# A change to a kernel

A Trainium2 kernel in raw Bass for eight cores. Each change is traced through the code before it is run; then its result is given, and at the end why.

## The inputs

From the reference program:

~~~python
kernel_name = 'mk_sandwich_d1_jaxref_r8_0d72cb'
_drawn_inputs = setup_inputs
def setup_inputs(seed: int=0):
    np.random.seed(seed)
    _w = jnp.asarray
    def _L0_attn_setup():
        import jax, jax.numpy as jnp
        import numpy as np
        HEADS = 16
        DIM_HEAD = 64
        key = jax.random.key(seed)
        ks = jax.random.split(key, 5)
        b, n, dim = (4, 256, 128)
        return {'x': jax.random.normal(ks[0], (b, n, dim), dtype=jnp.float32), 'Wq': jax.random.normal(ks[1], (dim, HEADS * DIM_HEAD), dtype=jnp.float32) * dim ** (-0.5), 'Wkv': jax.random.normal(ks[2], (dim, DIM_HEAD), dtype=jnp.float32) * dim ** (-0.5), 'null_kv': jax.random.normal(ks[3], (DIM_HEAD,), dtype=jnp.float32), 'Wout': jax.random.normal(ks[4], (HEADS * DIM_HEAD, dim), dtype=jnp.float32) * (HEADS * DIM_HEAD) ** (-0.5)}
    _L0_attn_in = _L0_attn_setup()
    def _L0_ffn_setup():
        import jax, jax.numpy as jnp
        import numpy as np
        DIM = 128
        HIDDEN = 512
        E = 8
        K = 2
        def _ffn_hidden(h, multiple_of=32):
            h = int(2 * h / 3)
            return multiple_of * ((h + multiple_of - 1) // multiple_of)
        EXP_HID = _ffn_hidden(HIDDEN)
        SH_HID = _ffn_hidden(HIDDEN // 2)
        def _swiglu(t, a, b, c):
            return jax.nn.silu(t @ a) * (t @ c) @ b
        key = jax.random.key(seed)
        ks = jax.random.split(key, 8)
        def xavier(k, shape, fan_in, fan_out):
            lim = np.sqrt(6.0 / (fan_in + fan_out)).astype(np.float32)
            return jax.random.uniform(k, shape, jnp.float32, -lim, lim)
        return {'x': jax.random.normal(ks[0], (2, 256, DIM), jnp.float32), 'gate_w': xavier(ks[1], (E, DIM), DIM, E), 'w1': xavier(ks[2], (E, DIM, EXP_HID), DIM, EXP_HID), 'w2': xavier(ks[3], (E, EXP_HID, DIM), EXP_HID, DIM), 'w3': xavier(ks[4], (E, DIM, EXP_HID), DIM, EXP_HID), 'sw1': xavier(ks[5], (DIM, SH_HID), DIM, SH_HID), 'sw2': xavier(ks[6], (SH_HID, DIM), SH_HID, DIM), 'sw3': xavier(ks[7], (DIM, SH_HID), DIM, SH_HID)}
    _L0_ffn_in = _L0_ffn_setup()
    _d = {'L0_attn_x': _L0_attn_in['x'], 'L0_attn_Wq': _L0_attn_in['Wq'], 'L0_attn_Wkv': _L0_attn_in['Wkv'], 'L0_attn_null_kv': _L0_attn_in['null_kv'], 'L0_attn_Wout': _L0_attn_in['Wout'], 'L0_ffn_gate_w': _L0_ffn_in['gate_w'], 'L0_ffn_w1': _L0_ffn_in['w1'], 'L0_ffn_w2': _L0_ffn_in['w2'], 'L0_ffn_w3': _L0_ffn_in['w3'], 'L0_ffn_sw1': _L0_ffn_in['sw1'], 'L0_ffn_sw2': _L0_ffn_in['sw2'], 'L0_ffn_sw3': _L0_ffn_in['sw3']}
    _x0 = _d['L0_attn_x']
    _d['L0_attn_x'] = jax.random.normal(jax.random.fold_in(jax.random.key(seed), 1), (2, 1024, 128), dtype=_x0.dtype)
    del _x0
    return _d
def setup_inputs(seed=0):
    import zlib
    import numpy as np
    out = dict(_drawn_inputs(seed))
    spreads = {}
    factors = {}
    for name, (base, spread) in spreads.items():
        noise = np.random.default_rng([zlib.crc32(name.encode()), seed]).standard_normal(out[name].shape)
        drawn = base * np.exp(spread * noise) if base else spread * noise
        out[name] = jnp.asarray(drawn.astype(out[name].dtype))
    for name, factor in factors.items():
        out[name] = (out[name] * factor).astype(out[name].dtype)
    return out
~~~

## The kernel

This version passes the check below. Parts that the changes do not touch are left out, as marked.

~~~python
from contextlib import ExitStack
import numpy as np
import concourse.bass as bass
from concourse import mybir
F32 = mybir.dt.float32
F32R = mybir.dt.float32r
BF16 = mybir.dt.bfloat16
ALU = mybir.AluOpType
ACT = mybir.ActivationFunctionType
AX_X = mybir.AxisListType.X
CORES = 8
P = 128
CH = 512
EPS = 1e-5
MASKED = -1.0e38
LOWEST = -3.0e38
def pieces_of_hidden(experts, hid, shared_hid):
    shared = [(c, min(P, shared_hid - c), None) for c in range(0, shared_hid, P)]
    pieces = shared[:1]
    owners = []
    for c in range(0, experts * hid, P):
        owner = (c // hid, (c + P - 1) // hid)
        if owner[0] != owner[1] or owner not in owners:
            owners.append(owner)
        pieces.append((shared_hid + c, P, len(owners) - 1))
    return pieces + shared[1:]
def wide_parts(p, dh, experts, tiles, heads, group):
    def spans(sizes):
        ends = np.cumsum(sizes)
        return [(int(e) - n, int(e)) for e, n in zip(ends, sizes)]
    return spans([p, 2 * dh, experts, 1, tiles]), spans([p, heads * group, 3 * p + 2, heads * tiles])
def gate_patterns(experts, hid):
    patterns = []
    for c in range(0, experts * hid, P):
        owner = (c + np.arange(P)) // hid
        if owner[0] != owner[-1] or not patterns or patterns[-1][-1] != owner[0] or patterns[-1][0] != owner[0]:
            patterns.append(owner)
    return patterns
def sandwich_layer(nc, x_own, x_keys, wq, wide_f, wide_b, wout, w_up, sw2, w2, select, out):
    TOK, D = x_own.shape
    N = x_keys.shape[0]
    DH = 64
    HEADS = wq.shape[1] // DH
    QH = 4
    QUADS = HEADS // QH
    PAIRS = HEADS // 2
    KB = N // P
    STRIDE = N // TOK
    TB = TOK // P
    GQ = P // QH
    E = select.shape[0] - DH
    UNITS_UP = w_up.shape[2]
    SHID = sw2.shape[0]
    HID = w2.shape[0] // E
    K_SCALE = float(DH) ** -0.5
    assert D == P and DH == 64 and N == 2 * CH and TB == 2 and GQ * KB == TOK and KB == 8
    PIECES = pieces_of_hidden(E, HID, SHID)
    NPC = len(PIECES)
    SHARED = [i for i, (_, _, gate) in enumerate(PIECES) if gate is None]
    gated = {i: n for n, i in enumerate(i for i in range(NPC) if i not in SHARED)}
    GATES = select.shape[1]
    COLS = QH * TOK
    HALF = COLS // 2
    ORDER = [[0], [1, 7], [2, 6], [3, 5], [4]]
    BLOCKED = [[(0, 0), (1, 0), (3, 0)], [(2, 0)], [(0, 1), (1, 1)], [(2, 1), (3, 1)], [(4, 1), (6, 1)],
# ... lines 66 to 75 left out
    S, NPB, QB = len(steps), 3, 3
    start.append(S)
    LQ = start[QUADS - 1]
    WEIGH_AT = [(0,), (), (1, 2), (), (3, 4)]
    BLOCK_STEPS = 2
    def total(parts):
        return sum(QH * (t1 - t0) for _, t0, t1 in parts)
    def others(s):
        return [part for part in steps[s][1] if part[0]]
    def first_tile_of(s):
        q, end = steps[s][0], steps[s][1][0][2]
        return next(i for i in range(start[q], start[q + 1]) if steps[i][1][0][0] == 0 and steps[i][1][0][2] == end)
    def edge_groups(s):
        q = steps[s][0]
        if s == start[q + 1] - 1:
            return (KB // 2, KB) if q == QUADS - 1 else (0, KB)
        return (0, KB // 2) if s == LQ + BLOCK_STEPS - 1 else None
# ... lines 93 to 111 left out
    U = len(units)
    SLOTS = 1 + max(u[3] for u in units)
    MB = 3
    FIRST_FILL = {1: ["max"] * 3, 2: ["max"] * 5, 3: ["max"] * 5 + ["q"], 4: ["max"] * 1, 5: ["mt"]}
    WARM = (24, 3, 3, 8)
    FILL = {0: ["max"] * 4, 1: ["max"] * 4 + ["q"], 2: ["max"] * 5, 3: ["max", "den", "mt"], 4: []}
# ... lines 118 to 121 left out
        for pos, kinds in (FILL if q else FIRST_FILL).items():
# ... lines 123 to 135 left out
    HALF_UNITS, TURN_AT = sum(u[0] < KB // 2 for u in units), 7
# ... lines 137 to 139 left out
        for pos, made in sorted(fill_of(q).items()):
# ... lines 141 to 143 left out
    KEYS_AT_A_TIME = ((0, KB // 4), (KB // 4, KB // 2), (KB // 2, KB))
    NORM_ENGINE = ["dve", "dve", "act", "dve"] * 2
    NORM_NO = [NORM_ENGINE[:t + 1].count(engine) for t, engine in enumerate(NORM_ENGINE)]
    NCHUNK = 8
    CW = UNITS_UP // NCHUNK
    assert CW * NCHUNK == UNITS_UP
    with ExitStack() as ctx:
        def sb(name, shape, dt=F32):
            return ctx.enter_context(nc.sbuf_tensor(name, shape, dt))
        def sem(name):
            return ctx.enter_context(nc.semaphore(name))
# ... lines 155 to 172 left out
        q_split = sb("q_split", [P, QB, COLS], F32R)
        q_hi = sb("q_hi", [P, 2, COLS], F32R)
# ... lines 175 to 195 left out
        NRAW = 4
        wu_raw = sb("wu_raw", [P, NRAW, 2, CW])
        wu_hi, wu_lo = sb("wu_hi", [P, 2, UNITS_UP], F32R), sb("wu_lo", [P, 2, UNITS_UP], F32R)
        down_w = sb("down_w", [P, NPC, D])
# ... lines 200 to 202 left out
        BEHIND = min(NPC - 1, early_pieces.shape[1] - NPC)
        assert BEHIND + keys_pieces.shape[1] >= NPC and all(rows == P for _, rows, _ in PIECES[:-1])
        def down_low_part(i0, i1):
            return early_pieces[:, NPC + i0:NPC + i1, :] if i1 <= BEHIND else keys_pieces[:, i0 - BEHIND:i1 - BEHIND, :]
        NH, NHS = NPB * COLS // TOK, 2 * COLS // TOK
        hidden_hi, hidden_lo = [part[:, 0:2].rearrange("p q (c n) -> p (q c) n", n=TOK) for part in (q_hi, q_split)]
        down_sb = sb("down_sb", [P, TOK])
        silu_sb = xk_sb[:].rearrange("p t d -> p (t d)")[:, 0:3 * TOK].rearrange("p (i n) -> p i n", n=TOK)
        hidden = probs[:].rearrange("p s (c n) -> p (s c) n", n=TOK)
        result = sb("result", [P, TB, D])
        scores = ctx.enter_context(nc.psum_tensor("scores", [P, 2, 2, CH], F32))
        o_ps = ctx.enter_context(nc.psum_tensor("o_ps", [P, CH], F32))
        misc = ctx.enter_context(nc.psum_tensor("misc", [P, MB, CH], F32))
# ... lines 216 to 222 left out
        var_ready, sqrt_done, norm_done = sem("var_ready"), sem("sqrt_done"), sem("norm_done")
        rstd_ready, shift_ready, norm_act = sem("rstd_ready"), sem("shift_ready"), sem("norm_act")
        wout_centered, squared = sem("wout_centered"), sem("squared")
        x1_ready, x1_done = sem("x1_ready"), sem("x1_done")
        x_summed, mean_ready = sem("x_summed"), sem("mean_ready")
        eps_ready, tables_set = sem("eps_ready"), sem("tables_set")
        turned, t_high, t_low = sem("turned"), sem("t_high"), sem("t_low")
        consts_ready, weights_high, weights_low = sem("consts_ready"), sem("weights_high"), sem("weights_low")
        kv_filled, kv_high, kv_copied, kv_low = sem("kv_filled"), sem("kv_high"), sem("kv_copied"), sem("kv_low")
        v_turned, v_copied = sem("v_turned"), sem("v_copied")
        minus_ready, q_left = sem("minus_ready"), sem("q_left")
        q_filled, q_high, q_copied, q_low = sem("q_filled"), sem("q_high"), sem("q_copied"), sem("q_low")
        unit_filled, unit_max, m_ready = sem("unit_filled"), sem("unit_max"), sem("m_ready")
        mt_filled, rows_ready, rows_cleared = sem("mt_filled"), sem("rows_ready"), sem("rows_cleared")
        scores_ready, probs_ready, edge_ready = sem("scores_ready"), sem("probs_ready"), sem("edge_ready")
        av_done, o_copied, summed, sums_ready = sem("av_done"), sem("o_copied"), sem("summed"), sem("sums_ready")
        den_filled, den_turned, inv_small = sem("den_filled"), sem("den_turned"), sem("inv_small")
        inv_ready, o_done, proj_filled = sem("inv_ready"), sem("o_done"), sem("proj_filled")
        up_high, up_low = sem("up_high"), sem("up_low")
        logits_filled, logits_shifted, exp_done = sem("logits_filled"), sem("logits_shifted"), sem("exp_done")
        comb_ready, comb_turned, comb_high, comb_low = (sem("comb_ready"), sem("comb_turned"), sem("comb_high"),
                                                        sem("comb_low"))
        wide_filled, wide_copied = sem("wide_filled"), sem("wide_copied")
        down_high, down_low, hidden_high, hidden_low = (sem("down_high"), sem("down_low"), sem("hidden_high"),
                                                        sem("hidden_low"))
# ... lines 248 to 252 left out
        KV_BANKS, V_BANKS = (scores[:, 1, 1, :], o_ps[:]), (o_ps[:], scores[0:KB, 1, 1, 0:DH])
        O_LAST, DEN_LAST = [misc[:, use_no[kind, QUADS - 1, i] % MB, :] for kind, i in (("o", 1), ("den", 0))]
        O_BANKS = (o_ps[:], O_LAST)
        PROJ_BANKS = (misc[:, use_no["proj", QUADS - 1, 0] % MB, :], scores[:, 0, 0, :])
        TURN_BANKS = [scores[:, 1, t, 0:P] for t in range(TB)]
        LOGIT_BANK, WIDE_BANKS = DEN_LAST, (PROJ_BANKS[0], O_LAST)
        DOWN_BANK = o_ps[:, 0:TOK]
        END_BANKS = (DEN_LAST[:, 0:D], PROJ_BANKS[0][:, 0:D])
        def step_cols(s):
            return scores[:, s % 2, :, :].rearrange("p b n -> p (b n)")
        def query_bank(q):
            return misc[:, use_no["q", q, 0] % MB, :] if q else scores[:, 1, 0, :]
        def queries_of(part, q, odd):
            return part[:, q % QB, :].rearrange("p (g r a n) -> p r a g n", g=KB, r=2, n=GQ)[:, odd]
        def rounded_queries(q):
            return q_split if q else q_hi
        def pairs_of(bank):
            return bank.rearrange("p (a g n) -> p a g n", a=QH // 2, g=KB)
        def parity_of(part, odd):
            return part.rearrange("p (g r n) -> p g r n", r=2, n=GQ * QH // 2)[:, :, odd]
        def own_tokens(part):
            return part.rearrange("p (k n) -> p k n", k=KB)[:, :, 0:GQ]
        def up_bank(i):
            bank = O_LAST
            if i != UP_BANKS:
                n = i - (i > UP_BANKS)
                bank = scores[:, n // 2 % 2, n % 2, :]
            return bank.rearrange("p (m n) -> p m n", m=2)
        def chunk(c):
            return slice(c * CW, (c + 1) * CW)
        HIGH_AT = {1: (0, 1), 3: (2,), 4: (3,), 7: (4,), 9: (5,), 12: (6,), 14: (7,)}
        LOW_ON_POOL = {3: 2, 5: 3, 8: 4, 10: 5}
        LOW_FIRST = 2
        COPY_AT = 2
        UP_BANKS, WIDEN_AT = 4, 6
        FIRST_AT = (9, 10)
        LAG, SEL_AT = 10, 5
        SPLIT_LAG, SPLIT_END, CLOSING = 7, 3, 6
        split_at = {}
        for j in range(NPC):
            lag = SPLIT_LAG - max(0, min(SPLIT_LAG - SPLIT_END, (j - CLOSING) // 2))
            split_at.setdefault(min(j + lag, NPC), []).append(j)
        DOWN_CUT = [(0, BEHIND), (BEHIND, 2 * BEHIND), (2 * BEHIND, NPC - 1), (NPC - 1, NPC)]
        DOWN_AT = {LQ - 4: (0,), LQ - 2: (1,), LQ - 1: (2, 3)}
        QW = QH * DH
        def chunks_for(i):
            c0, rows, _ = PIECES[i]
            return (c0 + rows - 1) // CW + 1
        def tiles_of(engine, tiles=range(KB)):
            return [t for t in tiles if NORM_ENGINE[t] == engine]
        def add_up(eng, s):
            q = steps[s][0]
            eng.wait_ge(probs_ready, s + 1)
            eng.wait_ge(av_done, first_tile_of(s) + 1)
            off, n = 0, sums_after[s] - len(others(s))
            for kb, t0, t1 in others(s):
                w = QH * (t1 - t0)
                eng.wait_ge(summed, n) if n else None
                acc = psums[:, q % 2, QH * t0:QH * t1]
                eng.tensor_tensor(acc, acc, probs[:, step_no[s] % NPB, off:off + w], ALU.add).then_inc(summed, 1)
                off, n = off + w, n + 1
        @block.sync
        def _(sp):
            for loaded, (t0, t1) in zip(keys_loaded, KEYS_AT_A_TIME):
                sp.dma_start(xk_sb[:, t0:t1, :], x_keys[t0 * P:t1 * P, :].rearrange("(t p) d -> p t d", p=P)
                             ).then_inc(loaded, 16)
            sp.dma_start(wide_sb[:], wide_f).then_inc(wide_loaded, 16)
            sp.dma_start(wq_raw[:, 0:QW], wq[:, 0:QW]).then_inc(wq_loaded, 16)
            sp.dma_start(wideb_sb[:], wide_b).then_inc(masks_loaded, 16)
            sp.dma_start(wq_raw[:, QW:], wq[:, QW:]).then_inc(wq_rest_loaded, 16)
            for c in range(NCHUNK):
                if c == 1:
                    sp.dma_start(x_sb[:], x_own.rearrange("(t p) d -> p t d", p=P)).then_inc(own_loaded, 16)
                    sp.dma_start(wout_sb[:], wout.rearrange("(p k) n -> k p n", k=P)).then_inc(wout_loaded, 16)
                    sp.dma_start(sel_raw, select.rearrange("e g n -> e (g n)")).then_inc(sel_loaded, 16)
                if c == NRAW:
                    for i in SHARED:
                        c0, rows, _ = PIECES[i]
                        sp.dma_start(down_w[0:rows, i, :], sw2[c0:c0 + rows, :]).then_inc(down_loaded, 16)
                    sp.dma_start(down_w[:, min(gated):max(gated) + 1, :], w2.rearrange("(i p) d -> p i d", p=P)
                                 ).then_inc(down_loaded, 16)
                if c >= NRAW:
                    sp.wait_ge(up_low, c - NRAW + 1)
                sp.dma_start(wu_raw[:, c % NRAW, :, :], w_up[:, :, chunk(c)]).then_inc(up_loaded[c], 16)
            for t in range(TB):
                sp.wait_ge(result_ready, t + 1)
                sp.dma_start(out[t * P:(t + 1) * P, :], result[:, t, :]).then_inc(stored, 16)
            sp.wait_ge(stored, 16 * TB)
        DOWN_LOADS = 16 * (len(SHARED) + 1)
        @block.gpsimd
        def _(pool):
            pool.memset(key_scale[:], K_SCALE)
            pool.memset(eps_sb[:], EPS).then_inc(eps_ready, 1)
            pool.memset(m_all[:], 0.0)
            pool.memset(m_part[:], LOWEST).then_inc(consts_ready, 1)
            pool.memset(q_hi[:].bitcast(F32), 0.0).then_inc(rows_cleared, 1)
            def low(n, low_part, raw, high):
                pool.wait_ge(weights_high, n)
                pool.tensor_tensor(low_part, raw, high.bitcast(F32), ALU.subtract).then_inc(weights_low, 1)
            def low_experts(c):
                pool.wait_ge(up_high, c + 1)
                pool.tensor_tensor(wu_lo[:, :, chunk(c)], wu_raw[:, c % NRAW, :, :],
                                   wu_hi[:, :, chunk(c)].bitcast(F32), ALU.subtract).then_inc(up_low, 1)
            pool.wait_ge(norm_done, len(tiles_of("dve")) // 2)
# ... lines 357 to 359 left out
            low(3, wq_lo[:, QW:], wq_raw[:, QW:], wq_hi[:, QW:])
            pool.wait_ge(q_high, 2)
            for half in (slice(0, HALF), slice(HALF, COLS)):
                pool.tensor_copy(q_split[0:DH, 0, half], q_hi[0:DH, 0, half].bitcast(F32)).then_inc(q_copied, 1)
            for h in range(2):
                pool.wait_ge(kv_high, 2 + h)
# ... lines 366 to 387 left out
            low_experts(NCHUNK - 1)
            pool.wait_ge(scores_ready, S)
            for n, (i0, i1) in enumerate(DOWN_CUT):
                rows = PIECES[i0][1]
# ... lines 392 to 407 left out
        def _(act):
            def deviations(n, first, tiles):
                act.wait_ge(var_ready, n)
                act.activation(std[:, first:first + tiles], mv[:, first:first + tiles, 1], ACT.Sqrt, bias=eps_sb[:]
                               ).then_inc(sqrt_done, 1)
            def sum_squares(n, src):
                act.activation(squares[:], src, ACT.Square, accum_out=square_sum[:, n:n + 1]).then_inc(squared, 1)
                act.wait_ge(squared, n + 1)
            def square_roots(n, end):
                act.activation(std[:, n:end], square_sum[:, n:end], ACT.Sqrt, bias=eps_sb[:], scale=1.0 / D
                               ).then_inc(sqrt_done, 1)
            def load_table(n, func):
                act.activation(scratch[:, n:n + 1], eps_sb[0:1, :], func).then_inc(tables_set, 1)
            def high_tokens(n, dst, bank):
                act.wait_ge(turned, n)
                act.activation(dst, bank, ACT.Copy).then_inc(t_high, 1)
            def high_queries(q):
                bank = pairs_of(query_bank(q))
                act.wait_ge(q_filled, q + 1)
                if q == 0:
                    act.wait_ge(rows_cleared, 1)
                for odd in range(2 if q else 1):
                    act.activation(queries_of(rounded_queries(q), q, odd)[0:DH], bank[odd * DH:(odd + 1) * DH], ACT.Copy
                                   ).then_inc(q_high, 1)
            def copy_queries(q):
                act.wait_ge(q_high, 2 * (q + 1))
                act.activation(q_hi[0:DH, q % 2, :], q_split[0:DH, q % QB, :].bitcast(F32), ACT.Copy
                               ).then_inc(q_copied, 1)
            def high_experts(c):
                act.wait_ge(up_loaded[c], 16)
                act.activation(wu_hi[:, :, chunk(c)], wu_raw[:, c % NRAW, :, :], ACT.Copy).then_inc(up_high, 1)
            def high_down(n):
                if n == 0:
                    act.wait_ge(down_loaded, DOWN_LOADS)
                    act.wait_ge(q_filled, QUADS)
                i0, i1 = DOWN_CUT[n]
                rows = PIECES[i0][1]
                act.activation(down_hi[0:rows, i0:i1, :], down_w[0:rows, i0:i1, :], ACT.Copy).then_inc(down_high, 1)
            def take_heads(q, src, dst):
                if q >= 2:
                    act.wait_ge(o_done, q - 1)
                act.activation(dst, src, ACT.Copy).then_inc(o_copied, 1)
            act.wait_ge(eps_ready, 1)
            load_table(0, ACT.Sqrt)
            def normalized(h):
                act.wait_ge(shift_ready, h + 1)
                for t in tiles_of("act", range(h * KB // 2, (h + 1) * KB // 2)):
                    act.activation(xn[:, t, :], xk_sb[:, t, :], ACT.Identity, bias=shift[:, t:t + 1],
                                   scale=rstd[:, t:t + 1]).then_inc(norm_act, 1)
            deviations(1, 0, KB // 2)
            act.wait_ge(wide_loaded, 16)
            act.activation(wkv_hi[:], wkv_raw, ACT.Copy).then_inc(weights_high, 1)
            act.activation(minus_ident[0:DH, DH:2 * DH], ident[0:DH, 0:DH], ACT.Copy, scale=-1.0).then_inc(minus_ready, 1)
            normalized(0)
            deviations(2, KB // 2, KB // 2)
            act.wait_ge(wq_loaded, 16)
            act.activation(wq_hi[:, 0:QW], wq_raw[:, 0:QW], ACT.Copy).then_inc(weights_high, 1)
            normalized(1)
            high_tokens(1, xk_hi[:, 0:CH], scores[:, 0, 0, :])
            act.activation(kf[:, 0:1], null_col[0:DH, :], ACT.Copy, scale=K_SCALE).then_inc(kv_copied, 1)
            act.activation(k_hi[:, 0:1], null_col, ACT.Copy, scale=K_SCALE).then_inc(kv_high, 1)
            high_tokens(2, xk_hi[:, CH:], scores[:, 0, 1, :])
            act.wait_ge(wq_rest_loaded, 16)
            act.activation(wq_hi[:, QW:], wq_raw[:, QW:], ACT.Copy).then_inc(weights_high, 1)
            def high_keys(h):
                act.wait_ge(kv_filled, h + 1)
                act.activation(k_hi[:, 1 + h * CH:1 + (h + 1) * CH], KV_BANKS[h], ACT.Copy, scale=K_SCALE
                               ).then_inc(kv_high, 1)
            high_keys(0)
            high_queries(0)
            high_keys(1)
            for h in range(2):
                act.activation(kf[:, 1 + h * CH:1 + (h + 1) * CH], KV_BANKS[h][0:DH], ACT.Copy, scale=K_SCALE
                               ).then_inc(kv_copied, 1)
            act.wait_ge(q_left, 1)
            for odd in range(2):
                act.activation(queries_of(q_split, 0, odd)[DH:P],
                               pairs_of(query_bank(0))[odd * DH:(odd + 1) * DH], ACT.Copy
                               ).then_inc(q_low, 1)
            load_table(1, ACT.Exp)
            act.wait_ge(v_turned, 1)
            act.activation(v_sb[:], V_BANKS[0].rearrange("p (k d) -> p k d", d=DH), ACT.Copy).then_inc(v_copied, 1)
            act.activation(v_edge[:], V_BANKS[1], ACT.Copy).then_inc(v_copied, 1)
            act.activation(gate_hi[:], gate_raw, ACT.Copy).then_inc(weights_high, 1)
            for s, (q, parts) in enumerate(steps):
                pos, first = place[s], 0
                act.wait_ge(scores_ready, s + 1)
                if parts[0][0] == 0:
                    _, t0, t1 = parts[0]
                    if q >= 2 and t0 == 0:
                        act.wait_ge(den_filled, q - 1)
                    first = QH * (t1 - t0)
# ... lines 500 to 508 left out
                if edge_groups(s):
                    e0, e1 = (QH * g for g in edge_groups(s))
                    act.activation(probs_edge[:, q % 2, e0:e1],
                                   step_cols(s)[0:KB, total(parts):total(parts) + e1 - e0], ACT.Exp
                                   ).then_inc(edge_ready, 1)
                if pos == 0 and q:
                    act.wait_ge(av_done, s)
                    take_heads(q - 1, o_ps[:], o_sb[:, (q - 1) % 2, :])
                for kind, of, _ in fill_of(q).get(pos - 1, []):
                    if kind == "q":
                        high_queries(of)
                if s == SEL_AT:
                    act.wait_ge(sel_loaded, 16)
                    act.activation(sel[:].rearrange("e g n -> e (g n)"), sel_raw, ACT.Copy).then_inc(sel_ready, 1)
                if pos == COPY_AT and q < QUADS - 1:
                    copy_queries(q + 1)
                for c in HIGH_AT.get(s, ()):
                    high_experts(c)
                for n in DOWN_AT.get(s, ()):
                    high_down(n)
                if s == BLOCK_STEPS - 1:
                    high_queries(1)
            load_table(2, ACT.Sqrt)
            act.wait_ge(x_summed, 1)
            act.activation(x_mean[:], x_sum[:], ACT.Copy, scale=1.0 / D).then_inc(mean_ready, 1)
            for t in range(TB):
                act.wait_ge(proj_filled, t + 1)
                sum_squares(2 * t, PROJ_BANKS[t][:, 0:D])
# ... lines 537 to 546 left out
            def silu(i):
                rows = PIECES[i][1]
                act.wait_ge(up_filled, i + 1)
                if i >= 3:
                    act.wait_ge(hidden_ready, i - 2)
                act.activation(silu_sb[0:rows, i % 3, :], up_bank(i)[0:rows, 0, :], ACT.Silu).then_inc(silu_done, 1)
            def high_hidden(i):
                rows, gate = PIECES[i][1:]
                if gate is None:
                    act.wait_ge(hidden_ready, i + 1)
                else:
                    act.wait_ge(scaled, gated[i] + 1)
                if i >= NHS:
                    act.wait_ge(down_done, i - NHS + 1)
                act.activation(hidden_hi[0:rows, i % NHS, :], hidden[0:rows, i % NH, :], ACT.Copy
                               ).then_inc(hidden_high, 1)
            for i in range(NPC + 1):
                if i < NPC:
                    silu(i)
                if i == UP_BANKS - 1:
                    act.wait_ge(comb_turned, 1)
                    act.activation(comb_t[0:E, :], WIDE_BANKS[0][0:E, 0:TOK], ACT.Copy).then_inc(comb_high, 1)
                if WIDEN_AT <= i + 1 < WIDEN_AT + GATES // 2:
                    k = i + 1 - WIDEN_AT
                    act.wait_ge(wide_filled, k + 1)
                    act.activation(comb_wide[:, 2 * k:2 * k + 2, :],
                                   WIDE_BANKS[k % 2].rearrange("p (g n) -> p g n", g=2), ACT.Copy
                                   ).then_inc(wide_copied, 1)
                for j in split_at.get(i, ()):
# ... lines 576 to 578 left out
            for t in range(TB):
                tokens = slice(t * P, (t + 1) * P)
                act.activation(down_sb[:, tokens], DOWN_BANK[:, tokens], ACT.Copy).then_inc(down_copied, 1)
            for t in range(TB):
                act.wait_ge(end_turned, t + 1)
# ... lines 584 to 586 left out
        def _(pe):
# ... lines 588 to 600 left out
            def queries(q):
                bank = take(("q", q, 0)) if q else query_bank(0)
                for weights, tokens in ((wq_hi, xk_hi), (wq_lo, xk_hi), (wq_hi, xk_lo)):
                    if q == 0:
                        pe.wait_ge(t_high if tokens is xk_hi else t_low, 2)
                    for j in range(2):
                        mm = pe.matmul(bank[:, j * TOK:(j + 1) * TOK], weights[:, (2 * q + j) * P:(2 * q + j + 1) * P],
                                       own_tokens(tokens), start=j == 0 and weights is wq_hi and tokens is xk_hi,
                                       stop=tokens is xk_lo, skip_group_check=True)
                mm.then_inc(q_filled, 1)
            def maximum_unit(q, i):
                g, c0, n, _, _ = units[i]
                queries_now = q_split[:, q % QB, :] if q else q_hi[:, 0, :]
                if i == 0:
                    pe.wait_ge(q_low if q else q_high, 2 * (q + 1))
                if q == 0:
                    pe.wait_ge(kv_high, 2 if c0 + n <= CH else 3)
                bank = take(("max", q, i))
                mm = pe.matmul(bank[:, 0:n], queries_now[:, g * P:(g + 1) * P], k_hi[:, c0:c0 + n], start=True,
                               stop=True)
                mm.then_inc(unit_filled, 1)
            def turn_maxima(q, half=1):
                pe.wait_ge(m_ready, q + half + 1)
                bank = take(("mt", q, half))
                pe.matmul(bank[DH:DH + KB, 0:P], m_all[:], ident, start=True, stop=True).then_inc(mt_filled, 1)
            def denominators(q):
                pe.wait_ge(sums_ready, q + 1)
                bank = take(("den", q, 0))
                for odd in range(2):
                    mm = pe.matmul(bank[odd * DH:(odd + 1) * DH, :], key_scale[:], parity_of(psums[:, q % 2, :], odd),
                                   start=True, stop=True, skip_group_check=True)
                mm.then_inc(den_filled, 1)
            def score(s):
                q, parts = steps[s]
                par, pos = q % 2, place[s]
                if pos == 0:
                    pe.wait_ge(q_low, 2 * (q + 1))
                if q == 0 and pos in (0, BLOCK_STEPS):
                    pe.wait_ge(q_copied, 1 if pos == 0 else 2)
                if s >= 2:
                    pe.wait_ge(probs_ready, s - 1)
# ... lines 642 to 650 left out
                def high(kb, dst, cols, masked, first):
                    pe.matmul(dst, k_hi[:, kb * P:(kb + 1) * P], q_split[:, q % QB, cols], start=first, stop=False,
                              skip_group_check=True)
                def low(kb, dst, cols, masked, first):
                    return pe.matmul(dst, k_lo[:, kb * P:(kb + 1) * P], q_hi[:, par, cols], start=False, stop=True,
                                     skip_group_check=True)
                second = any(t1 > P for _, _, t1 in parts)
                if pos == 0 or s in (BLOCK_STEPS, LQ + BLOCK_STEPS):
                    for part in made:
                        high(*part)
                    if q == 0:
                        pe.wait_ge(kv_low, 1 if pos == 0 else 2)
                    else:
                        pe.wait_ge(q_copied, q + 2)
                    for part in made:
                        pe.wait_ge(rows_ready, 2 * q + (2 if part[2].stop > COLS // 2 else 1))
                        mm = low(*part)
                else:
                    if pos == 1:
                        pe.wait_ge(rows_ready, 2 * q + (2 if second else 1))
                    for part in made:
                        high(*part)
                        mm = low(*part)
                for _, dst, _, masked, _ in made:
                    if masked:
                        mm = pe.matmul(dst[:, 0:P], identb, maskt, start=False, stop=True, skip_group_check=True)
                if edge_groups(s):
                    e0, e1 = (QH * g for g in edge_groups(s))
                    dst, last = step_cols(s)[0:KB, at:at + e1 - e0], slice(GQ * e0 + GQ - 1, GQ * e1, GQ)
                    pe.matmul(dst, k_hi[:, P:N + 1:P], q_split[:, q % QB, last], start=True, stop=False)
                    pe.matmul(dst, k_lo[:, P:N + 1:P], q_hi[:, par, last], start=False, stop=True)
                    mm = pe.matmul(dst, identb[0:KB, 0:KB], maske[0:KB, e0:e1], start=False, stop=True,
                                   skip_group_check=True)
                mm.then_inc(scores_ready, 1)
            def edge_of(q, g0, g1, odd):
                return probs_edge[:, q % 2, QH * g0:QH * g1].rearrange("p (g r a) -> p g r a", r=2, a=QH // 2)[:, :, odd]
            def weigh(s):
                q, parts = steps[s]
                pe.wait_ge(probs_ready, s + 1)
                if place[s] == 0 and q:
                    pe.wait_ge(o_copied, q)
                bank = o_ps[:]
# ... lines 693 to 695 left out
                for kb, t0, t1 in parts:
                    w, dst = QH * (t1 - t0), slice(QH // 2 * t0, QH // 2 * t1)
                    src = probs[:, step_no[s] % NPB, off:off + w] if kb else psums[:, q % 2, QH * t0:QH * t1]
                    for odd in range(2):
                        mm = pe.matmul(bank[odd * DH:(odd + 1) * DH, dst], v_sb[:, kb, :], parity_of(src, odd),
                                       start=kb == 0 and (t0 == 0 or q == QUADS - 1), stop=False, skip_group_check=True)
                    off += w if kb else 0
                if edge_groups(s):
# ... lines 704 to 709 left out
            def denominators_of_edge(g0, g1):
                for odd in range(2):
                    mm = pe.matmul(DEN_LAST[odd * DH:(odd + 1) * DH, P // 2 * g0 + GQ - 1:P // 2 * g1:GQ],
                                   key_scale[0:KB, :], edge_of(QUADS - 1, g0, g1, odd), start=False, stop=True,
                                   skip_group_check=True)
                return mm
            def denominators_of_block(t):
                q, half = QUADS - 1, slice(t * HALF // 2, (t + 1) * HALF // 2)
                pe.wait_ge(summed, sums_after[LQ + BLOCK_STEPS - 1 if t == 0 else S - 1])
                if t == 0:
                    take(("den", q, 0))
                else:
                    pe.wait_ge(den_turned, QUADS)
                for odd in range(2):
                    mm = pe.matmul(DEN_LAST[odd * DH:(odd + 1) * DH, half], key_scale[:],
                                   parity_of(psums[:, q % 2, t * HALF:(t + 1) * HALF], odd), start=True, stop=False,
                                   skip_group_check=True)
                return denominators_of_edge(0, KB // 2) if t == 0 else mm
            def denominators_of_last_step():
                q, off = QUADS - 1, 0
                for kb, t0, t1 in others(S - 1):
                    w = QH * (t1 - t0)
                    for odd in range(2):
                        pe.matmul(DEN_LAST[odd * DH:(odd + 1) * DH, QH // 2 * t0:QH // 2 * t1], key_scale[:],
                                  parity_of(probs[:, step_no[S - 1] % NPB, off:off + w], odd), start=False, stop=True,
                                  skip_group_check=True)
                    off += w
                return denominators_of_edge(KB // 2, KB)
            def project(t, pairs, done=False):
                for p in pairs:
                    mm = pe.matmul(PROJ_BANKS[t][:, 0:D], heads_out[:, p, t * P:(t + 1) * P], wout_sb[:, p, :],
                                   start=p == 0, stop=p == PAIRS - 1)
                if done:
                    mm.then_inc(proj_filled, 1)
            def keep_warm(n, bank):
                some = key_scale[:].bitcast(BF16)
                for _ in range(n):
                    pe.matmul(bank.rearrange("p (j n) -> p j n", j=CH // P), some,
                              some.unsqueeze(1).broadcast_to([P, CH // P, P]), start=True, stop=True,
                              skip_group_check=True)
# ... lines 750 to 757 left out
            def keys_of(h, weights, tokens, first=False, last=False):
                return pe.matmul(KV_BANKS[h], weights[:], tokens[:, h * CH:(h + 1) * CH], start=first, stop=last)
# ... lines 760 to 799 left out
            weigh(1)
            def make(q, pos, part):
                for kind, of, i in fill_of(q).get(pos, [])[part]:
                    if kind == "q":
                        queries(of)
                    elif kind == "max":
                        maximum_unit(of, i)
                    elif kind == "mt":
                        turn_maxima(of)
                    else:
                        denominators(of)
            for s, (q, _) in enumerate(steps):
# ... lines 812 to 823 left out
                if s == LQ + BLOCK_STEPS:
                    denominators_of_block(0).then_inc(den_filled, 1)
                    take(("proj", QUADS - 1, 0))
                    pe.wait_ge(wout_centered, 1)
                    pe.wait_ge(o_done, QUADS - 1)
                    project(0, range(PAIRS - 2))
            denominators_of_block(1)
# ... lines 831 to 833 left out
            weigh(S - 1)
            pe.wait_ge(o_done, QUADS)
            project(0, range(PAIRS - 2, PAIRS), done=True)
            project(1, range(PAIRS - 2))
            pe.wait_ge(o_done, QUADS + 1)
            project(1, range(PAIRS - 2, PAIRS), done=True)
            def logits_of(t, parts):
                for tokens, gate in parts:
                    mm = pe.matmul(LOGIT_BANK[:, t * E:(t + 1) * E], tokens[:, t * P:(t + 1) * P], gate[:],
                                   start=t == 0 and tokens is xo_hi and gate is gate_hi, stop=tokens is xo_lo,
                                   skip_group_check=True)
                return mm
            def turn_tokens(t):
                pe.wait_ge(norm_done, len(tiles_of("dve")) + t + 1)
                pe.transpose(TURN_BANKS[t], xn[:, t, :], ident).then_inc(turned, 1)
# ... lines 849 to 851 left out
            pe.wait_ge(weights_low, 4)
            pe.wait_ge(den_turned, QUADS + 1)
            pe.wait_ge(t_high, 3)
            logits_of(0, ((xo_hi, gate_hi), (xo_hi, gate_lo)))
# ... lines 856 to 877 left out
            def down(i):
                rows = PIECES[i][1]
                parts = ((down_hi[:, i, :], hidden_hi, hidden_high),
                         (down_low_part(i, i + 1)[:, 0, :], hidden_hi, hidden_high),
                         (down_hi[:, i, :], hidden_lo, hidden_low))
                for n, (weights, units_part, ready) in enumerate(parts):
                    pe.wait_ge(ready, i + 1)
                    mm = pe.matmul(DOWN_BANK, weights[0:rows], units_part[0:rows, i % NHS, :],
                                   start=i == 0 and n == 0, stop=i == NPC - 1 and n == len(parts) - 1)
                mm.then_inc(down_done, 1)
            def spread_gate():
                pe.wait_ge(comb_ready, 1)
                for t in range(TB):
                    mm = pe.transpose(WIDE_BANKS[0][0:E, t * P:(t + 1) * P], comb[:, t, :], ident)
                mm.then_inc(comb_turned, 1)
            def widen(k):
                pe.wait_ge(comb_low, 1)
                pe.wait_ge(sel_ready, 1)
                if k >= 2:
                    pe.wait_ge(wide_copied, k - 1)
                elif k == 1:
                    pe.wait_ge(hidden_ready, UP_BANKS + 1)
                for j in range(2):
                    mm = pe.matmul(WIDE_BANKS[k % 2][:, j * TOK:(j + 1) * TOK], sel[:, 2 * k + j, :], comb_t[:],
                                   start=True, stop=True)
                mm.then_inc(wide_filled, 1)
# ... lines 904 to 920 left out
        def _(dve):
            links = [0]
            def link(ins):
                links[0] += 1
                ins.then_inc(vec, 1)
                dve.wait_ge(vec, links[0])
            def aggregate(first, tiles):
                for t in range(first, first + tiles):
                    done = dve.bn_aggr(mv[:, t, :], stats[:, t, :])
                done.then_inc(var_ready, 1)
            def low_tokens(n, dst, bank, high):
                dve.wait_ge(t_high, n)
                dve.tensor_tensor(dst, bank, high.bitcast(F32), ALU.subtract).then_inc(t_low, 1)
            def low_queries(q):
                bank = pairs_of(query_bank(q))
                for odd in range(2):
                    part = queries_of(q_split, q, odd)
                    dve.wait_ge(q_high, 2 * q + odd + 1)
                    dve.tensor_tensor(part[DH:P], bank[odd * DH:(odd + 1) * DH], part[0:DH].bitcast(F32),
                                      ALU.subtract).then_inc(q_low, 1)
            def maxima(q, i):
                g, _, n, slot, masked = units[i]
                dve.wait_ge(unit_filled, U * q + i + 1)
                if i == 0 and q:
                    dve.wait_ge(m_ready, q + 1)
                part, bank = m_part[:, g, slot:slot + 1], misc[:, use_no["max", q, i] % MB, 0:n]
                if masked:
                    dve.tensor_tensor_reduce(out=bank, in0=bank, in1=maskn[:, 3 * P + 2 - n:], scale=1.0,
                                             scalar=LOWEST, op0=ALU.add, op1=ALU.max, accum_out=part
                                             ).then_inc(unit_max, 1)
                else:
                    dve.tensor_reduce(part, bank, AX_X, ALU.max).then_inc(unit_max, 1)
            def whole_maxima(q, groups=slice(0, KB), n=U):
                dve.wait_ge(unit_max, U * q + n)
                if q or groups.start:
                    dve.wait_ge(mt_filled, q + 1 if q else 1)
                dve.tensor_reduce(m_all[:, groups], m_part[:, groups, :], AX_X, ALU.max).then_inc(m_ready, 1)
            def spread_rows(q, half):
                turned_max = misc[DH:DH + KB, use_no["mt", q, half if q == 0 else 1] % MB, 0:P]
                dve.wait_ge(mt_filled, half + 1 if q == 0 else q + 2)
                if q >= 2:
                    dve.wait_ge(scores_ready, start[q - 1])
                if q < 2 and half == 0:
                    dve.wait_ge(rows_cleared, 1)
                rows = q_hi[DH:DH + KB, q % 2, :].rearrange("p (g n) -> p g n", g=KB)
                groups = slice(half * KB // 2, (half + 1) * KB // 2)
                dve.tensor_tensor(rows[:, groups, :], turned_max.unsqueeze(1).broadcast_to([KB, KB // 2, P]),
                                  delta_sb[DH:DH + KB, groups].unsqueeze(2).broadcast_to([KB, KB // 2, P]), ALU.mult
                                  ).then_inc(rows_ready, 1)
            def normalize(n, bank, cols, pairs, tokens, source, copied):
# ... lines 971 to 982 left out
                else:
                    dve.wait_ge(av_done, LQ + BLOCK_STEPS if n == QUADS - 1 else S)
                if n == 0:
                    dve.wait_ge(sel_ready, 1)
# ... lines 987 to 989 left out
            def normalize_quad(q):
                normalize(q, misc[:, use_no["den", q, 0] % MB, :], slice(0, HALF), slice(2 * q, 2 * q + 2),
                          slice(0, TOK), o_sb[:, q % 2, :], True)
            def normalize_block(t):
                half = slice(t * HALF // 2, (t + 1) * HALF // 2)
                normalize(QUADS - 1 + t, DEN_LAST, half, slice(PAIRS - 2, PAIRS), slice(t * P, (t + 1) * P),
                          O_BANKS[t][:, half], False)
            def without_mean(dst, src, total, rows):
                return dve.scalar_tensor_tensor(out=dst, in0=total.broadcast_to([P, rows, D]), scalar=-1.0 / D, in1=src,
                                                op0=ALU.mult, op1=ALU.add)
# ... lines 1000 to 1007 left out
            def statistics(part):
                dve.wait_ge(keys_loaded[part], 16)
                for t in range(*KEYS_AT_A_TIME[part]):
                    done = dve.bn_stats(stats[:, t, :], xk_sb[:, t, :])
                return done
            def scales(h):
                half = slice(h * HK, (h + 1) * HK)
                dve.wait_ge(sqrt_done, h + 1)
                dve.reciprocal(rstd[:, half], std[:, half]).then_inc(rstd_ready, 1)
                dve.wait_ge(rstd_ready, h + 1)
                dve.scalar_tensor_tensor(out=shift[:, half], in0=mv[:, half, 0], scalar=-1.0, in1=rstd[:, half],
                                         op0=ALU.mult, op1=ALU.mult).then_inc(shift_ready, 1)
            HK = KB // 2
# ... lines 1021 to 1038 left out
            dve.tensor_copy(queries_of(q_hi, 0, 1)[0:DH],
                            pairs_of(query_bank(0))[DH:P]).then_inc(q_high, 1)
            dve.wait_ge(consts_ready, 2)
            for i in range(U):
# ... lines 1043 to 1073 left out
            def reciprocals(n, done, end):
                dve.wait_ge(sqrt_done, done)
                link(dve.reciprocal(rstd[:, n:end], std[:, n:end]))
            def norm_of_heads(t):
                n = 2 * t
                reciprocals(n, 3 + n, n + 1)
                dve.scalar_tensor_tensor(out=x1_rest[:, t, :], in0=PROJ_BANKS[t][:, 0:D], scalar=rstd[:, n:n + 1],
                                         in1=x_rest[:, t, :], op0=ALU.mult, op1=ALU.add).then_inc(x1_ready, 1)
            def norm_of_residual(t):
                n = 2 * t + 1
                reciprocals(n, 3 + n, n + 1)
                dve.tensor_scalar(xn[:, t, :], x1_rest[:, t, :], rstd[:, n:n + 1], None, ALU.mult
                                  ).then_inc(norm_done, 1)
# ... lines 1087 to 1119 left out
            def product(i):
                rows = PIECES[i][1]
                dve.wait_ge(silu_done, i + 1)
                if i >= NH:
                    dve.wait_ge(hidden_low, i - NH + 1)
                dve.tensor_tensor(hidden[0:rows, i % NH, :], silu_sb[0:rows, i % 3, :], up_bank(i)[0:rows, 1, :],
                                  ALU.mult).then_inc(hidden_ready, 1)
            def low_hidden(i):
                rows = PIECES[i][1]
                dve.wait_ge(hidden_high, i + 1)
                dve.tensor_tensor(hidden_lo[0:rows, i % NHS, :], hidden[0:rows, i % NH, :],
                                  hidden_hi[0:rows, i % NHS, :].bitcast(F32), ALU.subtract).then_inc(hidden_low, 1)
# ... lines 1132 to 1146 left out
def kernel(L0_attn_x, L0_attn_Wq, L0_attn_Wkv, L0_attn_null_kv, L0_attn_Wout, L0_ffn_gate_w, L0_ffn_w1, L0_ffn_w2,
# ... lines 1148 to 1153 left out
    B, N, D = x.shape
    per = CORES // B
    E, _, HID = L0_ffn_w1.shape
    QH, KB = 4, N // P
    GQ = P // QH
    def side_by_side(shared, w):
        return np.concatenate([np.asarray(shared), np.asarray(w).transpose(1, 0, 2).reshape(D, E * HID)], axis=1)
    patterns = gate_patterns(E, HID)
    DH = np.asarray(L0_attn_null_kv).shape[0]
# ... lines 1163 to 1175 left out
    def wide(spans, parts, dtype):
        a = np.zeros((P, spans[-1][1]), dtype)
        for (c0, c1), (r0, part) in zip(spans, parts):
            a[r0:r0 + part.shape[0], c0:c1] = part
        return a
# ... lines 1181 to 1185 left out
    for core in range(CORES):
# ... lines 1187 to 1190 left out
        query = per * np.tile(np.arange(GQ), QH) + c
# ... lines 1192 to 1200 left out
    args = [nc.dram_tensor(name, a.shape, mybir.dt.from_np(a.dtype), kind="ExternalInput").ap()
            for name, a in in_maps[0].items()]
    args.append(nc.dram_tensor("out", (N // per, D), F32, kind="ExternalOutput").ap())
# ... lines 1204 to 1211 left out
~~~

## The check

Each version is built for the chip and then run in the instruction-level simulator with its race detector on. The run must end, and the outputs must be finite and agree with the reference within bounds. A version can fail by a data race, a semaphore race, a deadlock, NaN or inf, wrong values, a read of memory that it has not written, or a refusal by the build. The simulator fills memory that was never written with NaN and refuses most reads of bytes that still belong to an earlier tile.

## Change 1, to the kernel above

~~~diff
--- before.py
+++ after.py
@@ -232,6 +232,7 @@
         v_turned, v_copied = sem("v_turned"), sem("v_copied")
         minus_ready, q_left = sem("minus_ready"), sem("q_left")
         q_filled, q_high, q_copied, q_low = sem("q_filled"), sem("q_high"), sem("q_copied"), sem("q_low")
+        q_moved = [sem(f"q_moved{q}") for q in range(1, QUADS)]
         unit_filled, unit_max, m_ready = sem("unit_filled"), sem("unit_max"), sem("m_ready")
         mt_filled, rows_ready, rows_cleared = sem("mt_filled"), sem("rows_ready"), sem("rows_cleared")
         scores_ready, probs_ready, edge_ready = sem("scores_ready"), sem("probs_ready"), sem("edge_ready")
@@ -283,7 +284,6 @@
         HIGH_AT = {1: (0, 1), 3: (2,), 4: (3,), 7: (4,), 9: (5,), 12: (6,), 14: (7,)}
         LOW_ON_POOL = {3: 2, 5: 3, 8: 4, 10: 5}
         LOW_FIRST = 2
-        COPY_AT = 2
         UP_BANKS, WIDEN_AT = 4, 6
         FIRST_AT = (9, 10)
         LAG, SEL_AT = 10, 5
@@ -313,6 +313,12 @@
                 off, n = off + w, n + 1
         @block.sync
         def _(sp):
+            def move_queries(q):
+                sp.wait_ge(q_high, 2 * (q + 1))
+                if q >= 2:
+                    sp.wait_ge(scores_ready, start[q - 1])
+                sp.dma_start(q_hi[0:DH, q % 2, :].bitcast(F32), q_split[0:DH, q % QB, :].bitcast(F32)
+                             ).then_inc(q_moved[q - 1], 16)
             for loaded, (t0, t1) in zip(keys_loaded, KEYS_AT_A_TIME):
                 sp.dma_start(xk_sb[:, t0:t1, :], x_keys[t0 * P:t1 * P, :].rearrange("(t p) d -> p t d", p=P)
                              ).then_inc(loaded, 16)
@@ -331,9 +337,13 @@
                         sp.dma_start(down_w[0:rows, i, :], sw2[c0:c0 + rows, :]).then_inc(down_loaded, 16)
                     sp.dma_start(down_w[:, min(gated):max(gated) + 1, :], w2.rearrange("(i p) d -> p i d", p=P)
                                  ).then_inc(down_loaded, 16)
+                if c == NRAW + 2:
+                    move_queries(1)
                 if c >= NRAW:
                     sp.wait_ge(up_low, c - NRAW + 1)
                 sp.dma_start(wu_raw[:, c % NRAW, :, :], w_up[:, :, chunk(c)]).then_inc(up_loaded[c], 16)
+            for q in range(2, QUADS):
+                move_queries(q)
             for t in range(TB):
                 sp.wait_ge(result_ready, t + 1)
                 sp.dma_start(out[t * P:(t + 1) * P, :], result[:, t, :]).then_inc(stored, 16)
@@ -429,10 +439,6 @@
                 for odd in range(2 if q else 1):
                     act.activation(queries_of(rounded_queries(q), q, odd)[0:DH], bank[odd * DH:(odd + 1) * DH], ACT.Copy
                                    ).then_inc(q_high, 1)
-            def copy_queries(q):
-                act.wait_ge(q_high, 2 * (q + 1))
-                act.activation(q_hi[0:DH, q % 2, :], q_split[0:DH, q % QB, :].bitcast(F32), ACT.Copy
-                               ).then_inc(q_copied, 1)
             def high_experts(c):
                 act.wait_ge(up_loaded[c], 16)
                 act.activation(wu_hi[:, :, chunk(c)], wu_raw[:, c % NRAW, :, :], ACT.Copy).then_inc(up_high, 1)
@@ -520,8 +526,6 @@
                 if s == SEL_AT:
                     act.wait_ge(sel_loaded, 16)
                     act.activation(sel[:].rearrange("e g n -> e (g n)"), sel_raw, ACT.Copy).then_inc(sel_ready, 1)
-                if pos == COPY_AT and q < QUADS - 1:
-                    copy_queries(q + 1)
                 for c in HIGH_AT.get(s, ()):
                     high_experts(c)
                 for n in DOWN_AT.get(s, ()):
@@ -661,7 +665,7 @@
                     if q == 0:
                         pe.wait_ge(kv_low, 1 if pos == 0 else 2)
                     else:
-                        pe.wait_ge(q_copied, q + 2)
+                        pe.wait_ge(q_moved[q - 1], 16)
                     for part in made:
                         pe.wait_ge(rows_ready, 2 * q + (2 if part[2].stop > COLS // 2 else 1))
                         mm = low(*part)
~~~

### Trace

1. Hunks in order.
 - A new list `q_moved` of QUADS-1 = 3 semaphores, one per quad 1..3.
 - `COPY_AT` removed.
 - `move_queries(q)` added on the sync queue: waits on `q_high` and (q >= 2) `scores_ready`, then a DMA `q_split[0:DH, q % QB]` to `q_hi[0:DH, q % 2]`, incrementing `q_moved[q-1]` by 16.
 - A call `move_queries(1)` at c == NRAW + 2 = 6, and calls for q = 2, 3 after the chunk loop.
 - `copy_queries` and its call removed from ACT.
 - PE's wait `q_copied, q + 2` becomes `q_moved[q - 1], 16`.

2. Names and counts. HEADS = 1024/64 = 16 and QH = 4, so QUADS = 4. The list has indices 0..2; PE indexes q-1 for q = 1, 2, 3 in the `else` of `if q == 0`. `QUADS` and `start` exist before their use. Three more semaphores next to the printed ones stay below the 256 on the core, of which some are reserved. No SBUF is added.

3. Is the DMA legal? Both sides are `[64, 1024]` SBUF views, dim 0 the partitions, rows of 4096 contiguous bytes. The Trainium skill's DMA page says a float32r destination always casts, and that a cast is for the GpSimd queue only. Here both sides carry `.bitcast(F32)`, so it is a plain copy and legal on SP. The descriptor count is tiny. The same bitcast on slices of these tensors is printed in `pool.tensor_copy(... q_hi[0:DH, 0, half].bitcast(F32))`.

4. Does the copy keep the values? For q >= 1, `rounded_queries(q)` is `q_split`, an F32R tile that ACT writes with rounding. Bytes already rounded are copied bit for bit, so `q_hi` holds what the old ACT Copy gave. Could a matmul reading F32R bytes written as F32 be refused? `pool.memset(q_hi[:].bitcast(F32), 0.0)` already writes the same tile that way, and `low` multiplies with all its partitions. A memset is a weaker precedent than a DMA; the Trainium skill does not say, so a small residue remains.

5. Read after write on the source. `q_high` counts: ACT gives 1 for quad 0, DVE 1 for quad 0 (`queries_of(q_hi, 0, 1)`), ACT 2 for each later quad: totals 2, 4, 6, 8. `sp.wait_ge(q_high, 4)` for q = 1, 6 for q = 2, 8 for q = 3. Two engines increment this semaphore; could 4 come without DVE's? `high_queries(1)` is in ACT's step s = BLOCK_STEPS-1 = 1, behind `scores_ready` 2. PE's score 0 waits `q_low` 2 and `q_copied` 1, and Pool's copies wait `q_high` 2, when only ACT's first and DVE's increment exist. So DVE's increment precedes all of quad 1's, and 4, 6, 8 have one meaning each.

6. Write after write with the memset. SP waits for no `rows_cleared`. But `high_queries(0)` has `if q == 0: act.wait_ge(rows_cleared, 1)` before its increment of `q_high`, and 4 includes that increment. The memset of slot 1 is therefore finished before the DMA to slot 1.

7. Write after read on the destination. Slot 0 is reused by q = 2, slot 1 by q = 3. Readers of slot 0 in quad 0: the maximum units, the low and edge matmuls on PE, Pool's copies, and a DVE part behind `q_left`. SP waits `scores_ready >= start[1]`: each step's increment sits on the last matmul of the step, edge matmuls included, and the Trainium skill's TensorE page has MATMULs complete in program order. Pool's copies are covered because PE waits `q_copied` 1 and 2 in quad 0. ACT's `q_low` follows `q_left`, and PE waits `q_low`. For q = 3 the wait is `start[2]`, which covers quad 1's reads of slot 1. For q = 1 no earlier reader of slot 1 is printed, so no wait is owed.
 DVE's `spread_rows` writes partitions 64..71 of the same slot; the DMA writes 0..63. Disjoint.

8. Write after read on the source. Slots read are 1, 2, 0 for q = 1, 2, 3. QB = 3 and q ends at 3, so only quad 3 reuses a slot, slot 0, which no earlier DMA read. Quad 3's DMA reads slot 0 after its own `q_high` 8. Later, `hidden_lo` reuses slots 0 and 1 and `hidden_hi` reuses `q_hi`; these come after the scores, which come after PE's waits on `q_moved`. All three DMAs are complete by then. DVE's `low_queries` writes `[DH:P]`, other partitions.

9. PE's consumption. At pos 0 of quads 1..3: high matmuls read `q_split`, then `pe.wait_ge(q_moved[q - 1], 16)`, then lows. At LQ + BLOCK_STEPS the same wait passes at once. Other steps of a quad follow in queue order. One DMA increments each semaphore, by 16 in total, so only full completion meets the wait; no DMA in flight shares it.

10. Does `q_copied` still close? Pool increments it twice, and PE's quad-0 waits are 1 and 2. No printed line waits for 3 or more. Parts of `take` and `score` are left out; they are not guessed at.

11. Removed ordering. The removed ACT copy also told PE that ACT had reached pos 2 of the previous quad. PE's `probs_ready, s - 1` in `score` at pos 0 already covers that step's exponentials; `weigh` waits `o_copied` itself; `q_low` covers `q_high`. ACT's own wait on `q_high` served only the removed copy.

12. Deadlock on the sync queue? At c = 4 SP waits `up_low` 1, at c = 5 `up_low` 2, then `move_queries(1)`. ACT converts chunks 0 and 1 at s = 1, from loads without an `up_low` wait, just before `high_queries(1)`. Pool's early `low_experts` calls are in left-out lines, but `LOW_ON_POOL` puts chunk 2 at 3, and the counts `up_high >= c + 1` suit increasing order, so chunks 0 and 1 come sooner. The first PE need of `q_moved[0]` is the pos 0 step of quad 1; `FIRST_FILL` names positions up to 5, so about step 6. No cycle there.
 Next SP waits `up_low` 3 and 4 for c = 6 and 7: chunks 2 and 3, at 3 and 5 on Pool, still quad 0 by that count. Even if chunk 3 came late, the first move behind it is that of `q_moved[1]`, needed in quad 2.

13. `move_queries(2)`: quad 0's scores and `high_queries(2)`, both needed before quad 2 in any order. `move_queries(3)`: quad 1's scores and `high_queries(3)`, likewise. Neither waits for anything PE does after its own `q_moved` wait. Chunks 6 and 7, used by ACT at s = 12 and 14, are issued before these two, behind only `move_queries(1)`, which needs s = 1. The result stores come after all moves. Queue order closes.

14. Weighing. The riskiest access is the DMA's write into a live `q_hi` slot; `sp.wait_ge(scores_ready, start[q - 1])` orders it after the old reads, and the per-quad `q_moved` orders the new ones. The missing `rows_cleared` is carried by `q_high`. What remains is the builder's view of an F32-typed DMA into F32R data, and the unprinted Pool order. The forecast is a pass.

Verdict before the run: it passes the check (chance of passing: 84 in 100).

### Result

The version passed the check. It also gave the right result on a Trainium2 chip.

## Why change 1 passed

A near version failed with a semaphore race:

~~~text
SemaphoreRace: SP (I-81) increments semaphore 153:q_moved from 16 to 32 and is not ordered after PE (I-918)'s wait for it >= 16, which can be met by SP (I-74) (incremented it to 16) and also by this update: on hardware the wait may pass after either.
~~~

From that version to this one:

~~~diff
--- before.py
+++ after.py
@@ -233,5 +233,5 @@
         minus_ready, q_left = sem("minus_ready"), sem("q_left")
         q_filled, q_high, q_copied, q_low = sem("q_filled"), sem("q_high"), sem("q_copied"), sem("q_low")
-        q_moved = sem("q_moved")
+        q_moved = [sem(f"q_moved{q}") for q in range(1, QUADS)]
         unit_filled, unit_max, m_ready = sem("unit_filled"), sem("unit_max"), sem("m_ready")
         mt_filled, rows_ready, rows_cleared = sem("mt_filled"), sem("rows_ready"), sem("rows_cleared")
@@ -319,5 +319,5 @@
                     sp.wait_ge(scores_ready, start[q - 1])
                 sp.dma_start(q_hi[0:DH, q % 2, :].bitcast(F32), q_split[0:DH, q % QB, :].bitcast(F32)
-                             ).then_inc(q_moved, 16)
+                             ).then_inc(q_moved[q - 1], 16)
             for loaded, (t0, t1) in zip(keys_loaded, KEYS_AT_A_TIME):
                 sp.dma_start(xk_sb[:, t0:t1, :], x_keys[t0 * P:t1 * P, :].rearrange("(t p) d -> p t d", p=P)
@@ -666,5 +666,5 @@
                         pe.wait_ge(kv_low, 1 if pos == 0 else 2)
                     else:
-                        pe.wait_ge(q_moved, 16 * q)
+                        pe.wait_ge(q_moved[q - 1], 16)
                     for part in made:
                         pe.wait_ge(rows_ready, 2 * q + (2 if part[2].stop > COLS // 2 else 1))
~~~

The riskiest point is how PE learns that a particular quad's copy has landed. The change replaces ACT's copy by DMAs that SP issues without waiting for the previous one to complete, so two moves can be in flight together. In the passing version each move has its own semaphore: `.then_inc(q_moved[q - 1], 16)` is the only increment of that semaphore, and `pe.wait_ge(q_moved[q - 1], 16)` can be met by that DMA alone.

The near version used one `q_moved` and waited `16 * q`. Its message names SP's increment from 16 to 32 as not ordered after PE's wait for at least 16, and says that wait can be met by either update. The printed code agrees: `move_queries(2)` waits for `q_high` 6 and `scores_ready >= start[1]`, and both can hold before PE passes its quad-1 wait; nor does SP wait for the first move to complete, so the second increment is not ordered after the first either. The Trainium skill's DMA page states the chip side: two DMAs in flight on one semaphore can fill each other's count, and completion is not FIFO per issuing engine.

The data hazards close too: `scores_ready, start[q - 1]` orders each reuse of a `q_hi` slot after the old quad's matmuls, and `q_high` at `2 * (q + 1)` orders the source.

The trace in hindsight. The forecast was right. Step 9 decided it: "One DMA increments each semaphore, by 16 in total". Step 11 holds: `low_queries` waits for `q_high` before each of its `q_low` increments, and at pos 0 of step s the wait for s - 1 increments covers steps up to s - 2, which include place 2 of the previous quad, where the removed copy sat. Step 7's "a DVE part behind `q_left`" is unsupported: the lines that increment `q_left` are left out, so the engine is not shown. Step 12 rested on left-out lines for Pool's order and for `fill_of`, and its "about step 6" is a guess; the run settles that no deadlock arises. Step 4's doubt about an F32 DMA into F32R bytes is settled by the build, the run and the chip's right result.

To carry over. When an engine's copies are replaced by DMAs that may overlap, check that each wait on a completion semaphore can be met only by the DMAs it counts: a semaphore per transfer, one wait for the total of all of them (as `act.wait_ge(down_loaded, DOWN_LOADS)` does here), or an order that holds the next DMA until the earlier wait has passed or the DMAs it counts have completed.
